# A change to a kernel

A Trainium2 kernel in raw Bass. Each change is traced through the code before it is run; then its result is given, and at the end why.

## The kernel

This version passes the check below. Parts that the changes do not touch are left out, as marked.

~~~python
from contextlib import ExitStack
import concourse.bass as bass
from concourse import mybir
F32 = mybir.dt.float32
FR = mybir.dt.float32r
BF16 = mybir.dt.bfloat16
F16 = mybir.dt.float16
I32 = mybir.dt.int32
U32 = mybir.dt.uint32
ALU = mybir.AluOpType
ACT = mybir.ActivationFunctionType
AX = mybir.AxisListType
# ... lines 13 to 20 left out
def flamingo(nc, x, ctx, ctxT, gates, wqT, wkT, wvT, woT, bq, bk, bv, bo, router_w, router_b,
             w13, w2e, w1T, conv_w, conv_b, w2T, out):
    B, C, D = ctx.shape
    T = x.shape[0]
    S = T // B
    KD = D // P
    NT = T // P
    TB = S // P
# ... lines 29 to 32 left out
    E = router_w.shape[2]
# ... lines 34 to 53 left out
    with ExitStack() as top:
# ... lines 55 to 59 left out
        gate = keep("gate", [P, 2, NT], F32)
# ... lines 61 to 83 left out
        n.S = S
        n.SCALE = SCALE
        n.T = T
        n.TB = TB
# ... lines 88 to 95 left out
        n.gate = gate
# ... lines 97 to 130 left out
def attention(nc, n):
    B, C, D, S, KD, NT, TB, HD, H, HG, NG, E = n.B, n.C, n.D, n.S, n.KD, n.NT, n.TB, n.HD, n.H, n.HG, n.NG, n.E
# ... lines 133 to 136 left out
    with ExitStack() as ctx:
        def sb(name, shape, dt, c=ctx):
            return c.enter_context(nc.sbuf_tensor(name, shape, dt))
        def sem(name, c=ctx):
            return c.enter_context(nc.semaphore(name))
# ... lines 142 to 153 left out
        with ExitStack() as c1:
# ... lines 155 to 199 left out
            def _(act):
                for s, h, (q, v) in zip(srcs, his, loaded):
                    act.wait_ge(q, v)
                    act.activation(h, s, ACT.Copy).then_inc(hi_done, 1)
# ... lines 204 to 206 left out
            def _(dve):
# ... lines 208 to 215 left out
                for half_b in range(2):
                    for m in range(NG):
                        dve.wait_ge(kv_full, use + 1)
                        bs = slice(half_b * B // 2, (half_b + 1) * B // 2)
                        dve.tensor_scalar(kc[:, bs, m, :],
                                          kv_ps[use % 4][:, 0:B // 2 * C].rearrange("p (b c) -> p b c", c=C),
                                          bk_s[:, m:m + 1], None, ALU.add).then_inc(kv_free, 1)
                        use += 1
                for b in range(B):
                    dve.wait_ge(kv_full, use + 1)
                    dve.tensor_tensor(vc[:, b], kv_ps[use % 4][0:C, :], bv_s[:], ALU.add).then_inc(kv_free, 1)
# ... lines 227 to 230 left out
                dve.tensor_scalar(bo_t[:], bo_s[:], tg[:, 0:1], None, ALU.mult)
# ... lines 232 to 368 left out
        def _(pool):
            def rstd(mv_sem, count, mv, ve, rs, out_sem, tmp_count):
                pool.wait_ge(mv_sem, count)
                pool.tensor_tensor(ve[:], mv[:, :, 1], eps[:], ALU.add).then_inc(rs_tmp, 1)
                pool.wait_ge(rs_tmp, tmp_count)
                pool.tensor_tensor(rs[:], ve[:], half[:], ALU.pow).then_inc(out_sem, 1)
            def run(s, b, mid, back, front, par=None):
# ... lines 376 to 379 left out
                if back:
                    pool.wait_ge(xres_in, s * 16)
                    for j in range(2):
                        pool.tensor_tensor(xres[:, j], xres[:, j], bo_t[:], ALU.add).then_inc(xb_done, 1)
# ... lines 384 to 389 left out
            def normalise(s, j):
                pool.wait_ge(ri_done, s * 2 + j + 1)
                pool.tensor_tensor(prob[:, j], prob[:, j], ri[:, j].unsqueeze(2).to_broadcast([P, H, C]),
                                   ALU.mult).then_inc(p_done, 1)
            whole(pool, run)
        @block.scalar
        def _(act):
            def hi(full, count, done, dst, src):
                act.wait_ge(full, count)
                act.activation(dst, src, ACT.Copy).then_inc(done, 1)
            def run(s, b, mid, back, front, par=None):
# ... lines 401 to 403 left out
                def keys(b):
                    for i in range(HG):
                        q = slice(i * HD, (i + 1) * HD)
                        act.activation(kbd[q, 0, :, i * C:(i + 1) * C], kc_heads(q, b),
                                       ACT.Copy).then_inc(bd_hi, 1)
                def tcopy(u, dst, done, parts=P):
                    i = t[u]
                    act.wait_ge(t_full, tb + i + 1)
                    act.activation(dst, t_ps[0:parts, i % 2].rearrange("p (a b) -> p a b", b=P), ACT.Copy).then_inc(done, 1)
                def exps(j):
                    for pair in range(2):
                        act.wait_ge(s_sub, s * 4 + 2 * j + pair + 1)
                        g = slice(pair * H // 2, (pair + 1) * H // 2)
                        act.activation(prob[:, j, g], prob[:, j, g], ACT.Exp, scale=n.SCALE).then_inc(e_done, 1)
                if mid:
                    exps(0)
                if back:
                    for i, u in enumerate(("o0", "o1")):
                        act.wait_ge(m_full, mb + m[u] + 1)
                        act.activation(oT[:, 0, 2 * i:2 * i + 2], m_ps[:, m[u] % 2].rearrange("p (a b) -> p a b", b=W2),
                                       ACT.Copy).then_inc(m_hi, 1)
                if mid and par == 0:
                    act.activation(vb[:], vc[:, ds(b, 1), :].rearrange("c o d -> c (o d)"), ACT.Copy).then_inc(v_done, 1)
# ... lines 427 to 447 left out
        def _(dve):
            def run(s, b, mid, back, front, par=None):
# ... lines 450 to 467 left out
                def softmax_in(j):
                    for pair in range(2):
# ... lines 470 to 473 left out
                        dve.tensor_reduce(mxp, sc, AX.X, ALU.max).then_inc(mx_done, 1)
# ... lines 475 to 477 left out
                def softmax_sum(j):
                    dve.wait_ge(e_done, s * 4 + 2 * j + 2)
                    dve.tensor_reduce(sm[:, j], prob[:, j], AX.X, ALU.add).then_inc(sum_done, 1)
# ... lines 481 to 496 left out
                if front:
                    dve.wait_ge(rs1_done, s + 2)
                    for j in range(2):
                        dve.tensor_scalar(xn[:, j], xin[:, j], mv1[:, j, 0:1], rs1[:, j:j + 1], ALU.subtract,
                                          ALU.mult).then_inc(xn_done, 1)
# ... lines 502 to 512 left out
                if back:
# ... lines 514 to 516 left out
                    for j in range(2):
                        u = f"w{j}"
                        dve.wait_ge(m_full, mb + m[u] + 1)
                        dve.scalar_tensor_tensor(out=x1[:, j], in0=m_ps[:, m[u] % 2], scalar=tg[:, 0:1], in1=xres[:, j],
                                                 op0=ALU.mult, op1=ALU.add).then_inc(m_free, 1)
# ... lines 522 to 529 left out
                if back:
# ... lines 531 to 533 left out
                    for j in range(2):
                        dve.tensor_scalar(xn2[:, j], x1[:, j], mv2[:, j, 0:1], rs2[:, j:j + 1], ALU.subtract,
                                          ALU.mult).then_inc(xn2_done, 1)
                for i in range(2):
                    if front:
                        u = f"q{i}"
                        for g in range(2):
                            dve.wait_ge(m_hi, hb + (2 if back else 0) + 2 * i + 2)
                            ins = dve.scalar_tensor_tensor(
                                out=qT[:, 1 - par, 1, 2 * i + g], in0=m_ps[:, m[u] % 2, g * W2:(g + 1) * W2],
                                scalar=bq_s[:, 2 * i + g:2 * i + g + 1], in1=qT[:, 1 - par, 0, 2 * i + g].bitcast(F32),
                                op0=ALU.add, op1=ALU.subtract)
                        ins.then_inc(m_free, 1)
# ... lines 547 to 551 left out
                if back:
                    for j in range(2):
                        u = f"r{j}"
                        dve.wait_ge(m_full, mb + m[u] + 1)
                        dve.tensor_tensor(logits[:, ds((s - 1) * 2 + j, 1), :].rearrange("p o e -> p (o e)"),
                                          m_ps[:, m[u] % 2, 0:E], rb[:], ALU.add).then_inc(m_free, 1)
# ... lines 558 to 664 left out
def experts(nc, n):
    NT, E, KD, D, KH, HID, NSH, NE = n.NT, n.E, n.KD, n.D, n.KH, n.HID, n.NSH, n.NE
    MT, MAXT, DH = n.MIN_TILES, n.MAXT, n.DH
    ident, logits, gate, slot, tg, mean = n.ident, n.logits, n.gate, n.slot, n.tg, n.mean
# ... lines 669 to 676 left out
    with ExitStack() as ctx:
        def sb(name, shape, dt):
            return ctx.enter_context(nc.sbuf_tensor("e_" + name, shape, dt))
        def sem(name):
            return ctx.enter_context(nc.semaphore("e_" + name))
# ... lines 682 to 690 left out
        before = sb("before", [P, P], BF16)
# ... lines 692 to 868 left out
        def _(act):
            act.wait_ge(dif_done, 1)
            act.activation(ex[:], dif[:], ACT.Exp).then_inc(ex_done, 1)
            def shared(t, last=False):
# ... lines 873 to 878 left out
                act.activation(hT[:, 0], h_ps[:], ACT.Copy).then_inc(h_hi, 1)
# ... lines 880 to 890 left out
            def routed(r, lead, last):
# ... lines 892 to 899 left out
                act.activation(hT[:, 0, 0:KH], h_ps[:, 0:KH], ACT.Copy).then_inc(h_hi, 1)
            def x_high(g):
                act.wait_ge(x_full, g + 1)
                act.activation(xeT[:, 0], x_ps[:], ACT.Copy).then_inc(x_hi, 1)
            def y_copy(r):
# ... lines 905 to 907 left out
                act.activation(ye[:], y_ps[:], ACT.Copy).then_inc(y_copied, 1)
# ... lines 909 to 932 left out
            for e in range(NSH):
                act.wait_ge(ws_in[e], 32)
                act.activation(w[:, e, 0], wraw[:, e], ACT.Copy).then_inc(ws_hi, 1)
# ... lines 936 to 964 left out
        def _(dve):
            steps = [0]
            def then(ins):
                steps[0] += 1
                ins.then_inc(route, 1)
                dve.wait_ge(route, steps[0])
            for t in range(NT):
                ins = dve.max(top8[:, t], logits[:, t])
            then(ins)
            for t in range(NT):
                ins = dve.max_index(idx8[:, t], top8[:, t], logits[:, t])
            then(ins)
# ... lines 977 to 979 left out
            for s in range(2):
                ins = dve.tensor_tensor(hot[:, s], idx[:, s].unsqueeze(2).to_broadcast([P, NT, E]),
                                        iota_e[:].unsqueeze(1).to_broadcast([P, NT, E]), ALU.is_equal)
            then(ins)
            dve.tensor_tensor(chosen[:], hot[:, 0], hot[:, 1], ALU.add).then_inc(chosen_done, 1)
            dve.wait_ge(counted, 1)
            then(dve.tensor_copy(tot[:], r_ps[:, 1].rearrange("p (t e) -> p e t", e=E)))
            for e in range(E):
                ins = dve.tensor_tensor_scan(cum[:, e], onesf[:], tot[:, e], 0.0, ALU.mult, ALU.add)
            then(ins)
            then(dve.tensor_tensor(big[:], cum[:, :, NT - 1:NT].to_broadcast([P, E, NT]),
                                   iota_t[:].unsqueeze(1).to_broadcast([P, E, NT]), ALU.is_gt))
            then(dve.tensor_reduce(tiles[:], big[:], AX.X, ALU.add))
            then(dve.tensor_scalar(tiles[:], tiles[:], float(MT), None, ALU.max))
            then(dve.tensor_tensor_scan(tcum[:], onesf[:, 0:E], tiles[:], 0.0, ALU.mult, ALU.add))
# ... lines 995 to 998 left out
            then(dve.scalar_tensor_tensor(out=base[:], in0=first[:, 0:E].unsqueeze(2).to_broadcast([P, E, NT]),
                                          scalar=float(P), in1=base[:], op0=ALU.mult, op1=ALU.add))
            then(dve.tensor_tensor(pos[:], r_ps[:, 0].rearrange("p (t e) -> p t e", e=E),
                                   base[:].rearrange("p e t -> p t e"), ALU.add))
            for s in range(2):
                ins = dve.tensor_tensor(sel[:, s], hot[:, s], pos[:], ALU.mult)
            then(ins)
            then(dve.tensor_reduce(posf[:], sel[:], AX.X, ALU.add))
            dve.tensor_copy(slot[:], posf[:]).then_inc(slot_done, 1)
            dve.wait_ge(ex_done, 1)
            then(dve.tensor_scalar(den[:], ex[:], 1.0, None, ALU.add))
            then(dve.reciprocal(den[:], den[:]))
            then(dve.tensor_scalar(gate[:, 0], den[:], tg[:, 2:3], None, ALU.mult))
            then(dve.tensor_tensor(gate[:, 1], gate[:, 0], ex[:], ALU.mult))
# ... lines 1013 to 1015 left out
            def shared(t, lead=True, last=False):
                for i in range(NSH):
                    dve.wait_ge(sg_done, t * NSH + i + 1)
                    dve.tensor_tensor(hh[:, i], u_ps[:, i, HID:2 * HID], sg[:, i], ALU.mult).then_inc(hh_done, 1)
# ... lines 1020 to 1028 left out
            def add_shared(t):
# ... lines 1030 to 1033 left out
                dve.scalar_tensor_tensor(out=x2[:], in0=y_ps[:], scalar=tg[:, 2:3], in1=xr[:], op0=ALU.mult,
                                         op1=ALU.add).then_inc(x2_done, 1)
            def routed(r, last):
                g = r + NT
                dve.wait_ge(sg_done, g + NT * (NSH - 1) + 1)
                dve.tensor_tensor(hh[:, 0], u_ps[:, 0, HID:2 * HID], sg[:, 0], ALU.mult).then_inc(hh_done, 1)
# ... lines 1040 to 1044 left out
            def quantise(c):
# ... lines 1046 to 1048 left out
                dve.tensor_scalar(raw, raw, inv[:, i:i + 1], MAGIC, ALU.mult, ALU.add).then_inc(fq_steps, 1)
# ... lines 1050 to 1063 left out
            dve.tensor_reduce(inv[:], s_ps[:, 0:2 * NC].rearrange("p (i c) -> p i c", c=NC), AX.X, ALU.add).then_inc(mean_steps, 1)
            dve.wait_ge(mean_steps, 1)
            dve.tensor_scalar(mean[:], inv[:], 1.0 / (D * DH), EPS_Q, ALU.mult, ALU.max).then_inc(mean_steps, 1)
# ... lines 1067 to 1156 left out
                pe.wait_ge(w_ready, q + 1)
                if q == 0:
                    routed(0, ring)
                    routed(1, ring, ring)
                    pe.wait_ge(bounds_done, 1)
                    first_tile = 2
                else:
                    first_tile = bound(pe, q)
                    routed(first_tile, ring, (ring - 1) % WB)
                    first_tile = first_tile + 1
                end = bound(pe, q + 1)
                final = q == E - 1
                with pe.Fori(first_tile, end - 1 if final else end) as r:
                    routed(r, ring, ring)
                if final:
                    routed(end - 1, ring, ring, True)
                    pe.wait_ge(y_copied, end - 1)
                    down(end + (NT - 1), (ring,))
def tail(nc, n):
    B, C, S, D, KD, TB, DH, KF = n.B, n.C, n.S, n.D, n.KD, n.TB, n.DH, n.KF
    ident, tg, gate, slot = n.ident, n.tg, n.gate, n.slot
    RING = 4
    HB = 2
    XB = 4
    OFFSET = 1536.0
    ROUND = MAGIC + float(0x6600)
    with ExitStack() as ctx:
        def sb(name, shape, dt=F32):
            return ctx.enter_context(nc.sbuf_tensor("t_" + name, shape, dt))
        def sem(name):
            return ctx.enter_context(nc.semaphore("t_" + name))
        def psum(name, shape):
            return ctx.enter_context(nc.psum_tensor("t_" + name, shape, F32))
        w1q = sb("w1q", [P, KD, DH], FR)
        w2q = sb("w2q", [P, KF, D], BF16)
        cwr = sb("cwr", [P, KF, 3])
        cw = sb("cw", [P, KF, 3])
        cb = sb("cb", [P, KF])
        g2 = sb("g2", [P, 1])
        wsum = sb("wsum", [P, D], BF16)
        lift = sb("lift", [P, P], BF16)
        half = sb("half", [P, TB])
        eps = sb("eps", [P, TB])
        X = sb("x", [P, XB, TB, D])
        y = sb("y", [P, 4, D])
        craw = sb("craw", [C, 2, D])
        ctraw = sb("ctraw", [P, 2, KD, C])
        xw = sb("xw", [P, TB, D])
        xT = sb("xT", [P, TB, KD, P])
        pr = sb("pr", [P, TB, C])
        prT = sb("prT", [C, TB, P])
        st = sb("st", [P, 2, TB, 6])
        mv = sb("mv", [P, 2, TB, 2])
        ve = sb("ve", [P, 2, TB])
        rs = sb("rs", [P, 2, TB])
        nmr = sb("nmr", [P, 2, TB])
        nm = sb("nm", [P, TB])
        su = sb("su", [P, TB])
        ri = sb("ri", [P, TB])
        rt = sb("rt", [P, TB])
        ax = sb("ax", [P, TB])
        axi = sb("axi", [P, TB])
        sc = sb("sc", [P, TB])
        dq = sb("dq", [P, TB])
        xdT = sb("xdT", [P, 2, KD, TB, P], FR)
        h = sb("h", [P, HB, KF // 2, S, 2])
        am = sb("am", [P, 2, S])
        srow = sb("srow", [P, S])
        mx = sb("mx", [P, TB])
        mxc = sb("mxc", [P, TB])
        mi = sb("mi", [P, TB])
        s2 = sb("s2", [P, TB])
        d2 = sb("d2", [P, 2, TB])
        f_ps = psum("f_ps", [P, RING, 512])
        o_ps = psum("o_ps", [P, 2, D])
        q_ps = psum("q_ps", [P, 2, TB, P])
        x2_in = [sem(f"x2_in{i}") for i in range(XB)]
        y_in = [sem("y_in0"), sem("y_in1")]
        ctx_in = [sem("ctx_in0"), sem("ctx_in1")]
        cw_in = sem("cw_in")
# ... lines 1237 to 1243 stand in the diff
        mv1_done = sem("mv1_done")
        mv2_done = sem("mv2_done")
        rstd_steps = sem("rstd_steps")
        nmr1_done = sem("nmr1_done")
        nmr2_done = sem("nmr2_done")
        xn_done = sem("xn_done")
        xt_full = sem("xt_full")
        xt_copied = sem("xt_copied")
        s_full = sem("s_full")
        nm_done = sem("nm_done")
        e_done = sem("e_done")
        p_full = sem("p_full")
        p_copied = sem("p_copied")
        ri_done = sem("ri_done")
        rt_done = sem("rt_done")
        o_full = sem("o_full")
        x3_done = sem("x3_done")
        x4_done = sem("x4_done")
        ax_steps = sem("ax_steps")
        sc_done = sem("sc_done")
        q_done = sem("q_done")
        xd_done = sem("xd_done")
        xdt_full = sem("xdt_full")
        xdt_hi = sem("xdt_hi")
        xdt_lo = sem("xdt_lo")
        wsum_steps = sem("wsum_steps")
        f_full = sem("f_full")
        mid_tap = sem("mid_tap")
        prev_tap = sem("prev_tap")
        conv_done = sem("conv_done")
        h_done = sem("h_done")
        max_done = sem("max_done")
        amt_full = sem("amt_full")
        scale_steps = sem("scale_steps")
        row_full = sem("row_full")
        row_done = sem("row_done")
        u_done = sem("u_done")
        hq_done = sem("hq_done")
        y_full = sem("y_full")
        y_done = sem("y_done")
        out_done = sem("out_done")
        assert KF == 16 and TB == RING == XB and B >= 4
        def whole(run):
            for s in range(-2, B + 2):
                run(s, 0 <= s - 2, 0 <= s - 1 < B, 0 <= s < B, 0 <= s + 1 < B, s + 2 < B)
        f_uses, o_uses = [], []
        for s in range(-2, B + 2):
            if 2 <= s <= B:
                o_uses += [("y", s - 2, j) for j in range(TB)]
            if 0 <= s + 1 < B:
                f_uses += [("x", s + 1, j) for j in range(TB)]
                o_uses += [("o", s + 1, j) for j in range(TB)]
            if 0 <= s < B:
                f_uses += [("f", s, m) for m in range(KF)]
            if 0 <= s + 1 < B:
                f_uses += [("d", s + 1, j) for j in range(TB)]
        f_at = {u: i for i, u in enumerate(f_uses)}
        o_at = {u: i for i, u in enumerate(o_uses)}
        def f_bank(*use):
            return f_ps[:, f_at[use] % RING]
        def f_tiles(*use):
            return f_bank(*use).rearrange("p (k t) -> p k t", t=P)
        def o_bank(*use):
            return o_ps[:, o_at[use] % 2]
        def last_reader(kind, b, j):
            if kind == "f":
                return conv_done, b * KF + j + 1
            return {"x": xt_copied, "d": xdt_lo, "y": y_done, "o": x3_done}[kind], b * TB + j + 1
        halves = h[:].bitcast(F16)
        def tile(b, m):
            return h[:, b % HB, m // 2, :, m % 2]
        def rounded(b, k, j):
            return halves[:, b % HB, k // 2, j * P:(j + 1) * P, 2 * (k % 2)]
        lifts = {0: (3,), 1: (4,), 2: (5,), 3: (6,), 4: (7,), 5: (8,), 6: (9,), 12: (10,), 13: (11,), 14: (12,), 15: (13, 14, 15)}
        block = ctx.enter_context(nc.Block())
        @block.sync
        def _(sp):
            def load(b):
                sp.dma_start(X[:, b % XB], n.tile_rows(n.x2_d, b * TB, TB)).then_inc(x2_in[b % XB], 16)
            def load_ctx(b):
                sp.dma_start(craw[:, b % 2], n.ctx[b]).then_inc(ctx_in[b % 2], 16)
                sp.dma_start(ctraw[:, b % 2], n.ctxT[:, :, b * C:(b + 1) * C]).then_inc(ctx_in[b % 2], 16)
            def run(s, down, quant, up, cross, comb_next):
                if down:
                    sp.wait_ge(y_done, (s - 1) * TB)
                    sp.dma_start(n.tile_rows(n.out, (s - 2) * TB, TB), X[:, (s - 2) % XB]).then_inc(out_done, 16)
                if comb_next:
                    if s + 2 >= XB:
                        sp.wait_ge(out_done, (s - 1) * 16)
                    load(s + 2)
                    if s >= 0:
                        sp.wait_ge(o_full, (s + 1) * TB)
                    load_ctx(s + 2)
                if s == -2:
                    sp.dma_start(cwr[:], n.conv_w).then_inc(cw_in, 16)
                    sp.dma_start(cb[:], n.conv_b).then_inc(cw_in, 16)
                    sp.dma_start(w2q[:].rearrange("p k f -> p (k f)"), n.w2q_d[:, :]).then_inc(w2_in, 16)
            whole(run)
            sp.wait_ge(out_done, B * 16)
        @block.gpsimd
        def _(pool):
            rstds = [0]
            def gather(b, j):
                for i in range(2):
# ... lines 1348 to 1361 stand in the diff
            def rstd(which, mv_sem, b, done):
                pool.wait_ge(mv_sem, (b + 1) * TB)
                pool.tensor_tensor(ve[:, which], mv[:, which, :, 1], eps[:], ALU.add).then_inc(rstd_steps, 1)
                pool.wait_ge(rstd_steps, rstds[0] + 1)
                pool.tensor_tensor(rs[:, which], ve[:, which], half[:], ALU.pow).then_inc(rstd_steps, 1)
                pool.wait_ge(rstd_steps, rstds[0] + 2)
                pool.tensor_tensor(ve[:, which], mv[:, which, :, 0], rs[:, which], ALU.mult).then_inc(rstd_steps, 1)
                pool.wait_ge(rstd_steps, rstds[0] + 3)
                pool.tensor_scalar(nmr[:, which], ve[:, which], -1.0, None, ALU.mult).then_inc(done, 1)
                rstds[0] += 3
            def column_sums():
                part = h[:, 1, 0:2].rearrange("p a t w -> p (a t w)").bitcast(BF16).rearrange("p (e d) -> p e d", d=D)
                pool.wait_ge(w2_in, 16)
                pool.tensor_tensor(part[:, 0:8], w2q[:, 0:8], w2q[:, 8:16], ALU.add).then_inc(wsum_steps, 1)
                pool.wait_ge(wsum_steps, 1)
                pool.tensor_tensor(part[:, 0:4], part[:, 0:4], part[:, 4:8], ALU.add).then_inc(wsum_steps, 1)
                pool.wait_ge(wsum_steps, 2)
                pool.tensor_tensor(part[:, 0:2], part[:, 0:2], part[:, 2:4], ALU.add).then_inc(wsum_steps, 1)
                pool.wait_ge(wsum_steps, 3)
                pool.tensor_tensor(wsum[:], part[:, 0], part[:, 1], ALU.add).then_inc(wsum_steps, 1)
            def run(s, down, quant, up, cross, comb_next):
                def products(first, last):
                    for m in range(first, last):
                        ht = tile(s - 1, m)
                        pool.tensor_tensor(ht, ht, srow[:], ALU.mult).then_inc(u_done, 1)
                if s == 0:
                    column_sums()
                if quant and up:
# ... lines 1390 to 1407 stand in the diff
                    rstd(0, mv1_done, s + 2, nmr1_done)
            pool.memset(half[:], -0.5)
            pool.memset(eps[:], EPS_LN)
            pool.memset(lift[:], -OFFSET)
            for j in range(2):
                gather(0, j)
            pool.dma_start(w1q[:].rearrange("p k f -> p (k f)"), n.w1q_d[:, :]).then_inc(w1_in, 16)
            pool.wait_ge(cw_in, 32)
            pool.tensor_scalar(cw[:], cwr[:], n.mean[:, 0:1], None, ALU.mult).then_inc(cw_done, 1)
            pool.tensor_scalar(g2[:], n.mean[:, 1:2], tg[:, 3:4], 1.0 / 127.0, ALU.mult, ALU.mult).then_inc(cw_done, 1)
            whole(run)
        @block.scalar
        def _(act):
            def run(s, down, quant, up, cross, comb_next):
                def silu(m):
                    act.wait_ge(conv_done, s * KF + m + 1)
                    ht = tile(s, m)
                    act.activation(ht, ht, ACT.Silu).then_inc(h_done, 1)
                def lift_tile(m):
                    act.wait_ge(u_done, (s - 1) * KF + m + 1)
                    ht = tile(s - 1, m)
                    act.activation(ht, ht, ACT.Copy, bias=ROUND).then_inc(hq_done, 1)
                def scale_row():
                    act.wait_ge(row_full, s)
# ... lines 1432 to 1444 stand in the diff
                    if b >= 1:
                        act.wait_ge(xdt_full, b * TB)
                    for j in range(TB):
                        act.activation(xw[:, j], X[:, b % XB, j], ACT.Identity, bias=nmr[:, 0, j:j + 1],
                                       scale=rs[:, 0, j:j + 1]).then_inc(xn_done, 1)
                    for j in range(TB):
                        act.wait_ge(xt_full, b * TB + j + 1)
                        act.activation(xT[:, j], f_tiles("x", b, j), ACT.Copy).then_inc(xt_copied, 1)
                if quant:
                    scale_row()
                    if up:
                        for m in range(3):
                            lift_tile(m)
                if cross:
                    act.wait_ge(nm_done, b + 1)
                    for j in range(TB):
                        act.activation(pr[:, j], q_ps[:, 1, j, 0:C], ACT.Exp, bias=nm[:, j:j + 1],
                                       accum_out=su[:, j:j + 1]).then_inc(e_done, 1)
                if up and s >= 2:
                    act.wait_ge(y_full, (s - 1) * TB)
                if up and s == 0:
                    act.wait_ge(cw_done, 2)
                if up and s == 1:
                    act.wait_ge(wsum_steps, 4)
                for m in range(KF):
                    if up:
                        act.wait_ge(f_full, s * KF + m + 1)
                        act.activation(tile(s, m), f_bank("f", s, m), ACT.Identity, bias=cb[:, m:m + 1],
                                       scale=cw[:, m, 1:2]).then_inc(mid_tap, 1)
                        if m >= 1:
                            silu(m - 1)
                    if cross and m == 1:
                        act.wait_ge(p_full, b + 1)
                        act.activation(prT[:], q_ps[0:C, 0], ACT.Copy).then_inc(p_copied, 1)
# ... lines 1479 to 1486 stand in the diff
                            act.activation(xw[:, j], X[:, b % XB, j], ACT.Identity, bias=nmr[:, 1, j:j + 1],
                                           scale=rs[:, 1, j:j + 1]).then_inc(x4_done, 1)
                    if cross and m == 10:
                        act.wait_ge(sc_done, b + 1)
                        for j in range(TB):
                            act.activation(xw[:, j], xw[:, j], ACT.Copy, bias=MAGIC,
                                           scale=sc[:, j:j + 1]).then_inc(q_done, 1)
                if up:
                    silu(KF - 1)
                elif quant:
                    for m in range(KF):
                        lift_tile(m)
                if cross:
                    for j in range(TB):
                        act.wait_ge(xdt_full, b * TB + j + 1)
                        act.activation(xdT[:, 0, :, j], f_tiles("d", b, j), ACT.Copy).then_inc(xdt_hi, 1)
            whole(run)
        @block.vector
        def _(dve):
            stats = [0]
            def aggregate(which, first, done):
                for j in range(TB):
                    hold(dve, st_done, first + j + 1, n.passed_dve)
                    dve.bn_aggr(mv[:, which, j], st[:, which, j]).then_inc(done, 1)
            def run(s, down, quant, up, cross, comb_next):
                b = s + 1
                def outputs(j):
                    t = (s - 2) * TB + j
                    dve.wait_ge(y_full, t + 1)
                    acc = o_bank("y", s - 2, j) if s <= B else f_ps[:, j]
                    xb = X[:, (s - 2) % XB, j]
                    dve.scalar_tensor_tensor(out=xb, in0=acc, scalar=d2[:, s % 2, j:j + 1], in1=xb,
                                             op0=ALU.mult, op1=ALU.add).then_inc(y_done, 1)
                def token_scales():
                    dve.wait_ge(amt_full, s)
                    dve.tensor_reduce(mx[:], q_ps[:].rearrange("p i j t -> p j i t"), AX.XY, ALU.max).then_inc(scale_steps, 1)
                    dve.wait_ge(scale_steps, s * 4 - 3)
                    dve.tensor_scalar(mxc[:], mx[:], EPS_Q, None, ALU.max).then_inc(scale_steps, 1)
                    dve.wait_ge(scale_steps, s * 4 - 2)
                    dve.reciprocal(mi[:], mxc[:]).then_inc(scale_steps, 1)
                    if s == 1:
                        dve.wait_ge(cw_done, 2)
                    dve.tensor_scalar(d2[:, (s - 1) % 2], mxc[:], g2[:], None, ALU.mult)
                    dve.wait_ge(scale_steps, s * 4 - 1)
                    dve.tensor_scalar(s2[:], mi[:], 127.0, None, ALU.mult).then_inc(scale_steps, 1)
                def taps(m):
                    u = s * KF + m
                    f, ht = f_bank("f", s, m), tile(s, m)
                    dve.wait_ge(mid_tap, u + 1)
                    dve.scalar_tensor_tensor(out=ht[:, 1:S], in0=f[:, 0:S - 1], scalar=cw[:, m, 0:1], in1=ht[:, 1:S],
                                             op0=ALU.mult, op1=ALU.add).then_inc(prev_tap, 1)
                    dve.wait_ge(prev_tap, u + 1)
                    dve.scalar_tensor_tensor(out=ht[:, 0:S - 1], in0=f[:, 1:S], scalar=cw[:, m, 2:3], in1=ht[:, 0:S - 1],
                                             op0=ALU.mult, op1=ALU.add).then_inc(conv_done, 1)
                def half_max(i):
                    dve.wait_ge(h_done, s * KF + (i + 1) * KF // 2)
                    if s >= 1:
                        dve.wait_ge(amt_full, s)
                    src = h[:, s % HB, i * KF // 4:(i + 1) * KF // 4]
                    dve.tensor_reduce(am[:, i], src.rearrange("p i t w -> p t i w"), AX.XY, ALU.max,
                                      apply_absolute_value=True).then_inc(max_done, 1)
                def fused(j):
                    t = b * TB + j
                    xb = X[:, b % XB, j]
                    dve.wait_ge(o_full, t + 1)
                    dve.scalar_tensor_tensor(out=xb, in0=o_bank("o", b, j), scalar=rt[:, j:j + 1], in1=xb,
                                             op0=ALU.mult, op1=ALU.add).then_inc(x3_done, 1)
                    dve.wait_ge(x3_done, t + 1)
                    dve.bn_stats(st[:, 1, j], xb).then_inc(st_done, 1)
                    stats[0] += 1
                def row_max(j):
                    dve.wait_ge(x4_done, b * TB + j + 1)
                    dve.tensor_reduce(ax[:, j:j + 1], xw[:, j], AX.X, ALU.max, apply_absolute_value=True).then_inc(ax_steps, 1)
                def row_scales():
                    dve.wait_ge(ax_steps, b * (TB + 2) + TB)
                    dve.tensor_scalar(ax[:], ax[:], EPS_Q, None, ALU.max).then_inc(ax_steps, 1)
                    dve.wait_ge(ax_steps, b * (TB + 2) + TB + 1)
                    dve.reciprocal(axi[:], ax[:]).then_inc(ax_steps, 1)
                    dve.tensor_scalar(dq[:], ax[:], 1.0 / 127.0, None, ALU.mult)
                    dve.wait_ge(ax_steps, b * (TB + 2) + TB + 2)
                    dve.tensor_scalar(sc[:], axi[:], 127.0, None, ALU.mult).then_inc(sc_done, 1)
                def low(j):
# ... lines 1569 to 1574 stand in the diff
                if quant:
                    token_scales()
                if down and (up or not quant):
                    outputs(2)
                    outputs(3)
                if cross:
                    dve.wait_ge(s_full, b + 1)
                    dve.tensor_reduce(nm[:], q_ps[:, 1, :, 0:C], AX.X, ALU.max, negate=True).then_inc(nm_done, 1)
                for m in range(KF):
                    if up:
                        taps(m)
                    if cross and m == 0:
                        dve.wait_ge(e_done, b * TB + TB)
                        dve.reciprocal(ri[:], su[:]).then_inc(ri_done, 1)
                        dve.wait_ge(ri_done, b + 1)
                        dve.tensor_scalar(rt[:], ri[:], tg[:, 1:2], None, ALU.mult).then_inc(rt_done, 1)
                        dve.wait_ge(rt_done, b + 1)
                    if cross and m in (2, 4):
                        fused(m - 2)
                        fused(m - 1)
                    if cross and m == 4:
                        aggregate(1, stats[0] - TB, mv2_done)
                    if cross and m in (7, 8):
                        row_max(2 * m - 14)
                        row_max(2 * m - 13)
                    if cross and m == 8:
# ... lines 1601 to 1606 stand in the diff
                        ht = tile(s - 1, m)
                        dve.tensor_tensor(ht, ht, srow[:], ALU.mult).then_inc(u_done, 1)
                        if m in (3, 7):
                            outputs(2 + m // 4)
                if comb_next:
                    for j in range(TB):
                        dve.wait_ge(comb, (s + 2) * TB + j + 1)
                        dve.bn_stats(st[:, 0, j], X[:, (s + 2) % XB, j]).then_inc(st_done, 1)
                    stats[0] += TB
                    aggregate(0, stats[0] - TB, mv1_done)
                if cross:
                    low(0)
                if up:
                    half_max(1)
                if cross:
                    for j in range(1, TB):
                        low(j)
            whole(run)
        @block.tensor
        def _(pe):
            def empty(uses, at, use):
                if at[use] >= (RING if uses is f_uses else 2):
                    pe.wait_ge(*last_reader(*uses[at[use] - (RING if uses is f_uses else 2)]))
            def run(s, down, quant, up, cross, comb_next):
                b = s + 1
                def down_tile(j):
                    if j == 0:
                        pe.wait_ge(hq_done, (s - 1) * KF)
                        if s == 2:
                            pe.wait_ge(wsum_steps, 4)
                    empty(o_uses, o_at, ("y", s - 2, j))
                    acc = o_bank("y", s - 2, j)
                    pe.matmul(acc, lift[:], wsum[:], start=True, stop=False)
                    for k in range(KF):
                        mm = pe.matmul(acc, rounded(s - 2, k, j), w2q[:, k, :], start=False, stop=(k == KF - 1))
                    mm.then_inc(y_full, 1)
                def down_all():
                    for j in range(TB):
                        pe.matmul(f_ps[:, j], lift[:], wsum[:], start=True, stop=False)
                    for k in range(KF):
                        pe.wait_ge(hq_done, (s - 2) * KF + k + 1)
                        for j in range(TB):
                            mm = pe.matmul(f_ps[:, j], rounded(s - 2, k, j), w2q[:, k, :], start=False, stop=(k == KF - 1))
                            if k == KF - 1:
                                mm.then_inc(y_full, 1)
                def up_tile(m):
                    if m == 0:
                        pe.wait_ge(xdt_lo, (s + 1) * TB)
                        if s == 0:
                            pe.wait_ge(w1_in, 16)
                    empty(f_uses, f_at, ("f", s, m))
                    for k in range(KD):
                        for part in range(2):
                            mm = pe.matmul(f_bank("f", s, m), w1q[:, k, m * P:(m + 1) * P], xdT[:, part, k],
                                           start=(k == 0 and part == 0), stop=(k == KD - 1 and part == 1))
                    mm.then_inc(f_full, 1)
                def max_transposes():
                    pe.wait_ge(max_done, s * 2)
                    pe.wait_ge(p_copied, min(s + 1, B))
                    if s > 1:
                        pe.wait_ge(row_done, s - 1)
                    for i in range(2):
                        for j in range(TB):
                            mm = pe.transpose(q_ps[:, i, j], am[:, i, j * P:(j + 1) * P], ident[:])
                    mm.then_inc(amt_full, 1)
                def scale_row():
                    pe.wait_ge(scale_steps, s * 4)
                    for j in range(TB):
                        mm = pe.matmul(q_ps[:, 0, j], s2[:, j:j + 1].to_broadcast([P, P]), ident[:], start=True, stop=True)
                    mm.then_inc(row_full, 1)
                def normed_transposes():
                    for j in range(TB):
                        pe.wait_ge(xn_done, b * TB + j + 1)
                        empty(f_uses, f_at, ("x", b, j))
                        for k in range(KD):
                            mm = pe.transpose(f_tiles("x", b, j)[:, k], xw[:, j, k * P:(k + 1) * P], ident[:])
                        mm.then_inc(xt_full, 1)
                def scores():
                    pe.wait_ge(ctx_in[b % 2], b // 2 * 32 + 32)
                    if b >= 1:
# ... lines 1687 to 1740 left out
def kernel(x, ctx_1024, g_xattn, g_ffn, L0_xattn_Wq, L0_xattn_bq, L0_xattn_Wk, L0_xattn_bk, L0_xattn_Wv,
# ... lines 1742 to 1753 left out
    B, S, D = x.shape
# ... lines 1755 to 1758 left out
    ins = {
# ... lines 1760 to 1782 left out
    for name, a in ins.items():
# ... lines 1784 to 1790 left out
~~~

## The check

Each version is built for the chip and then run in the instruction-level simulator with its race detector on. The run must end, and the outputs must be finite and agree with the reference within bounds. A version can fail by a data race, a semaphore race, a deadlock, NaN or inf, wrong values, a read of memory that it has not written, or a refusal by the build. The simulator fills memory that was never written with NaN and refuses most reads of bytes that still belong to an earlier tile. The race detector takes semaphore waits and drains, with what follows from them, as order. Queue order serves between TensorE's matmuls and transposes, except in the row-tile case below; on another engine it does not order a compute instruction's write after an earlier compute instruction's read, whatever the distance. It also counts as data races, when nothing orders them, two engines on one PSUM bank and 32-partition quadrant, reads included; two matmuls from different row tiles of one tiling mode into one bank and quadrant; and two Pool instructions in which different Q7 cores both read or both write the same 16 partitions, the cores being counted from each operand's start partition. A wait on an engine's compute instruction covers its earlier compute instructions. Most reads of SBUF or PSUM bytes last written under another tensor's name are refused, padding included.

## Change 1, to the kernel above

~~~diff
--- before.py
+++ after.py
@@ -1237,7 +1237,6 @@
         w1_in = sem("w1_in")
         w2_in = sem("w2_in")
         cw_done = sem("cw_done")
-        gated = sem("gated")
         comb_first = sem("comb_first")
         comb = sem("comb")
         st_done = sem("st_done")
@@ -1348,14 +1347,8 @@
                     pool.indirect_dma_start(out=y[:, 2 * (j % 2) + i], out_offset=None, in_=n.ys_d[:, :],
                                             in_offset=bass.IndirectOffsetOnAxis(ap=slot[:, i, b * TB + j:b * TB + j + 1],
                                                                                 axis=0)).then_inc(y_in[j % 2], 16)
-            def combine(b, j):
+            def fetch_next(b, j):
                 t = b * TB + j
-                xb = X[:, b % XB, j]
-                pool.wait_ge(gated, t + 1)
-                pool.wait_ge(x2_in[b % XB], 16 * (b // XB + 1))
-                pool.tensor_tensor(xb, xb, y[:, 2 * (j % 2)], ALU.add).then_inc(comb_first, 1)
-                pool.wait_ge(comb_first, t + 1)
-                pool.tensor_tensor(xb, xb, y[:, 2 * (j % 2) + 1], ALU.add).then_inc(comb, 1)
                 if t + 2 < B * TB:
                     hold(pool, comb, t + 1, n.passed_pool)
                     gather((t + 2) // TB, (t + 2) % TB)
@@ -1390,18 +1383,18 @@
                     pool.wait_ge(row_done, s)
                     products(0, 10)
                 if comb_next:
-                    combine(s + 2, 0)
-                    combine(s + 2, 1)
+                    fetch_next(s + 2, 0)
+                    fetch_next(s + 2, 1)
                 if cross:
                     rstd(1, mv2_done, s + 1, nmr2_done)
-                if comb_next:
-                    combine(s + 2, 2)
-                    combine(s + 2, 3)
                 if cross:
                     for j in range(TB):
                         pool.wait_ge(q_done, (s + 1) * TB + j + 1)
                         pool.tensor_scalar(xw[:, j], xw[:, j], MAGIC, dq[:, j:j + 1], ALU.subtract,
                                            ALU.mult).then_inc(xd_done, 1)
+                if comb_next:
+                    fetch_next(s + 2, 2)
+                    fetch_next(s + 2, 3)
                 if quant and up:
                     products(10, KF)
                 if comb_next:
@@ -1432,13 +1425,6 @@
                     if s > 1:
                         act.wait_ge(u_done, (s - 1) * KF)
                     act.activation(srow[:], q_ps[:, 0], ACT.Copy).then_inc(row_done, 1)
-                def gate_experts(j):
-                    t = (s + 2) * TB + j
-                    act.wait_ge(y_in[j % 2], 32 * (t // 2 + 1))
-                    for i in range(2):
-                        yb = y[:, 2 * (j % 2) + i]
-                        ins = act.activation(yb, yb, ACT.Copy, scale=gate[:, i, t:t + 1])
-                    ins.then_inc(gated, 1)
                 b = s + 1
                 if cross:
                     act.wait_ge(nmr1_done, b + 1)
@@ -1479,8 +1465,6 @@
                     if quant and up:
                         for r in lifts.get(m, ()):
                             lift_tile(r)
-                    if comb_next and m in (2, 3, 5, 6):
-                        gate_experts(m - 2 if m < 4 else m - 3)
                     if cross and m == 7:
                         act.wait_ge(nmr2_done, b + 1)
                         for j in range(TB):
@@ -1569,6 +1553,16 @@
                     dve.wait_ge(xdt_hi, b * TB + j + 1)
                     dve.tensor_tensor(xdT[:, 1, :, j], f_tiles("d", b, j), xdT[:, 0, :, j].bitcast(F32),
                                       ALU.subtract).then_inc(xdt_lo, 1)
+                def combine(j):
+                    t = (s + 2) * TB + j
+                    xb = X[:, (s + 2) % XB, j]
+                    dve.wait_ge(y_in[j % 2], 32 * (t // 2 + 1))
+                    dve.wait_ge(x2_in[(s + 2) % XB], 16 * ((s + 2) // XB + 1))
+                    dve.scalar_tensor_tensor(out=xb, in0=y[:, 2 * (j % 2)], scalar=gate[:, 0, t:t + 1], in1=xb,
+                                             op0=ALU.mult, op1=ALU.add).then_inc(comb_first, 1)
+                    dve.wait_ge(comb_first, t + 1)
+                    dve.scalar_tensor_tensor(out=xb, in0=y[:, 2 * (j % 2) + 1], scalar=gate[:, 1, t:t + 1], in1=xb,
+                                             op0=ALU.mult, op1=ALU.add).then_inc(comb, 1)
                 if down:
                     outputs(0)
                     outputs(1)
@@ -1601,6 +1595,8 @@
                         row_scales()
                     if up and m == 10:
                         half_max(0)
+                    if comb_next and m in (5, 6, 12, 13):
+                        combine(m - 5 if m < 7 else m - 10)
                 if quant and not up:
                     dve.wait_ge(row_done, s)
                     for m in range(KF):
~~~

### Trace

1. Hunks in order.
 - The semaphore `gated` is dropped; `comb_first` and `comb` stay.
 - Pool's `combine(b, j)` becomes `fetch_next(b, j)`: both adds and their waits go; the `hold` on `comb` and the gather into `y` stay.
 - Pool's `run`: calls for j = 0, 1 stay in place; calls for j = 2, 3 move behind the `xd_done` loop, still ahead of `products(10, KF)`.
 - ACT loses `gate_experts` and its call at m = 2, 3, 5, 6.
 - DVE gains `combine(j)`, two `scalar_tensor_tensor` on `y`, `gate`, `X`, incrementing `comb_first` and `comb`.
 - DVE's m loop calls it at m = 5, 6, 12, 13 for j = 0, 1, 2, 3.

2. Waits removed with the old blocks: ACT's `y_in` wait, Pool's `gated`, `x2_in` and `comb_first` waits. DVE now has `dve.wait_ge(y_in[j % 2], 32 * (t // 2 + 1))`, the `x2_in` wait with the same value as before, and `dve.wait_ge(comb_first, t + 1)`. Nothing else printed waits on `gated`, so its removal leaves no stale wait.

3. Operands. `y` and `X` are F32 [P, D] slices in SBUF and `gate` is F32 `[P, 2, NT]`, so `gate[:, i, t:t + 1]` is a [P, 1] scalar, legal on DVE. All start at partition 0. The `gate` bytes come from `then(dve.tensor_scalar(gate[:, 0], ...` and `then(dve.tensor_tensor(gate[:, 1], ...`, and `then` waits on each result. Legal and written.

4. Could a gather overwrite `y` while DVE reads it? The gather for t + 2 reuses the two `y` rows of t. `hold(pool, comb, t + 1, n.passed_pool)` precedes it, and `comb` reaches t + 1 upon DVE's second operation, which follows the first through `comb_first`. The body of `hold` is left out; the reading taken is that it waits for the given value. For `y_in[0]`, t = 0 needs 32 and t = 2 needs 64; the second pair of gathers starts only after comb 1, so no increment from a later pair can meet an earlier wait.

5. Could `X` be reused early? `load(s + 2)` waits `out_done` at (s - 1) * 16 once s + 2 reaches 4, and `combine` waits for that load. `bn_stats` waits `comb` at (s + 2) * TB + j + 1. Ordered.

6. First trips. At s = -2 only `comb_next` is true. DVE at m = 5 combines t = 0 once the first gathers land; Pool passes comb 1 and gathers t = 2; m = 6 likewise gives t = 3; m = 12, 13 take t = 2, 3; Pool then gathers t = 4, 5. DVE's `aggregate` raises `mv1_done` and Pool's `rstd(0, ...)` passes.
 At s = -1 `cross` is added. Pool's new order is j = 0, 1 (comb from DVE m = 5, 6), `rstd(1)` (mv2 from m = 4), then `q_done`. ACT issues q at m = 10 after `sc_done`, which DVE gives at m = 8. Then j = 2, 3 wait on DVE m = 12, 13. No cycle there.
 At s = 0 `up` is added but `quant` is false, so ACT runs no `lift_tile` in the loop. DVE's `taps(13)` needs `mid_tap` 14, which ACT reaches without any `u_done` wait. No cycle.

7. At s = 1 `quant`, `up`, `cross` and `comb_next` can all hold, so `lifts` comes into play. Pool runs `products(0, 10)`, raising `u_done` to 10. The `fetch_next` calls for b = 3, j = 0, 1 are t = 12, 13 and wait comb 13 and 14.
 Does ACT reach m = 6 meanwhile? lifts 3 to 9 at m = 0 to 6 need `u_done` at most 10, all available. DVE therefore reaches its combines at m = 5 and 6, and Pool goes on to `rstd(1)` and the `xd_done` loop, fed at ACT m = 10.

8. Next Pool meets `fetch_next(3, 2)`, t = 14, and `fetch_next(3, 3)`, t = 15, ahead of `products(10, KF)`. The guard is `if t + 2 < B * TB`. With B = 4 the limit is 16 and neither 16 nor 17 passes, so no hold is made. With B above 4 both hold: Pool waits comb 15, then comb 16.
 comb 16 comes from DVE's `combine(3)` at m = 13. DVE issues it after `taps(13)`, whose `dve.wait_ge(mid_tap, u + 1)` with u = 29 asks for 30.
 `mid_tap` 30 is ACT's activation at m = 13. Before that, at m = 12, ACT runs `lift_tile(10)`, from `12: (10,)`, which does `act.wait_ge(u_done, (s - 1) * KF + m + 1)`, that is `u_done` ≥ 11.
 `u_done` 11 is the first product of `products(10, KF)`, which sits behind Pool's hold on comb 16.
 The circle is: ACT at lift 10 → Pool products(10) → Pool hold on comb 16 → DVE combine(3) → DVE taps(13) → ACT mid tap 13 → ACT lift 10. DVE can reach comb 15 at m = 12, since `mid_tap` 29 precedes the lift, but comb 16 is unreachable.

9. Does any other instruction raise `u_done`? DVE's `dve.tensor_tensor(ht, ht, srow[:], ALU.mult).then_inc(u_done, 1)` stands under `quant and not up`, which is false at s = 1. In the old order the j = 2, 3 combines depended on ACT's gating at m = 5, 6, before any lift beyond 9, so no such circle existed.

10. Is B above 4? The shapes are left out; the assert allows `B >= 4`. Code such as `if s + 2 >= XB: sp.wait_ge(out_done, ...)`, under `comb_next`, and `16 * (b // XB + 1)` only has effect when B exceeds XB = 4. The key projection also splits the batch in halves of `B // 2 * C` columns; `craw` puts C on partitions, so C ≤ 128, and a split forced by a 512-column bank would need B above 4. This is strong evidence, though not proof.

11. Weighing: the new DVE reads and writes are ordered by `y_in`, `x2_in`, `comb_first` and `comb`, so no race was found. The circle in steps 7 to 9 occurs on every schedule at s = 1 if B exceeds 4. The forecast is a hang in which ACT, Pool and DVE wait on one another; only B = 4 would spare it.

Verdict before the run: it deadlocks (chance of passing: 5 in 100).

### Result

The version failed with a data race.

~~~text
RaceCondition: Single-core race (core 0)
READ(t_eps) without proper synchronization with prior op WRITE(t_eps) which is Pool instruction #318, but this READ is only synchronized with Pool instructions through #316.
Prior Instruction I-6142 :  PL Memset out=[dt.float32@t_eps_set:[[4, 128], [1, 4]]] mode=Const constant=925353388 
Current Instruction I-6193 :  PL TensorTensor wait:S[t_mv1_done]>=4 out=[dt.float32@t_ve_set:[[8, 128], [1, 4]]] in=[dt.float32@t_mv_set+1:[[16, 128], [2, 4]], dt.float32@t_eps_set:[[4, 128], [1, 4]]] op=AluOpType.add  update:S[t_rstd_steps]++1
~~~

## Trying a fix

Pool #318 is `pool.memset(eps[:], EPS_LN)`; the current instruction is the first add in `rstd(0, mv1_done, ...)`, whose wait is `mv1_done` 4. Pool is known finished only through #316. Formerly Pool's own add raised `comb_first` and `pool.wait_ge(comb_first, t + 1)` covered the memsets. The change moved both to DVE; `comb` and `mv1_done` now report DVE work, and queue order does not count. Pool must wait on a Pool instruction behind the memsets: `cw_done` 2, once before `whole(run)`, suffices. `half` is read behind `rstd_steps`, `lift` behind `wsum_steps`, so neither needs more. Step 8's circle is separate and lies later, at s = 1: `products(10, KF)` must precede the hold for j = 3; the calls for j = 2, 3 move behind it.

~~~diff
--- before.py
+++ after.py
@@ -1393,9 +1393,9 @@
                         pool.tensor_scalar(xw[:, j], xw[:, j], MAGIC, dq[:, j:j + 1], ALU.subtract,
                                            ALU.mult).then_inc(xd_done, 1)
+                if quant and up:
+                    products(10, KF)
                 if comb_next:
                     fetch_next(s + 2, 2)
                     fetch_next(s + 2, 3)
-                if quant and up:
-                    products(10, KF)
                 if comb_next:
                     rstd(0, mv1_done, s + 2, nmr1_done)
@@ -1409,4 +1409,5 @@
             pool.tensor_scalar(cw[:], cwr[:], n.mean[:, 0:1], None, ALU.mult).then_inc(cw_done, 1)
             pool.tensor_scalar(g2[:], n.mean[:, 1:2], tg[:, 3:4], 1.0 / 127.0, ALU.mult, ALU.mult).then_inc(cw_done, 1)
+            pool.wait_ge(cw_done, 2)
             whole(run)
         @block.scalar
~~~

Reaching `cw_done` 2 requires both Pool operations behind the memsets, so `eps` is ordered before its first read; no later increment disturbs the count. With `products(10, KF)` first, ACT's lift 10 gets `u_done` 11, `mid_tap` 30 follows, and DVE reaches comb 16. The moved gathers serve only the next batch's j = 0, 1. The left-out body of `hold`, now waiting on DVE's count, is the main remaining risk. A pass is likely. Chance of passing: 85 in 100.

The patched version passed the check.

The run confirms the `eps` repair in the simulator (not run on a chip); it does not test the moved calls alone, and their circle needs B above 4, which no printed line gives. Of `comb` and `mv1_done`, only `comb` changed engines: DVE's `bn_aggr` raised `mv1_done` before too. The wait also covers `cw` and `g2`; the same wait, or a drain, just before the first `rstd` would serve.

## Why change 1 failed

The deciding rule is the check's: semaphore waits and drains give order, and a wait on an engine's compute instruction covers that engine's earlier compute instructions. Before the change, Pool's wait on its own add protected the setup writes as a side effect. So did its wait on `mv1_done`, because DVE raised that after waiting for Pool's `comb`. A wait on a DVE instruction covers DVE's earlier work and what DVE itself waited for; on the printed lines that now includes DMAs and DVE's own work, but no Pool compute instruction behind the memsets.

On a chip harm is unlikely. Both operands start at partition 0, so each Q7 core reads what it wrote itself. The Trainium skill's GPSIMD reference says that a core starts the next instruction after finishing its share of the last, and warns of stale reads across cores. Not run.

The trace in hindsight. Step 6 stopped short: "Pool's `rstd(0, ...)` passes" checked only that `mv1_done` arrives, not what orders the read of `eps`. Step 2 listed the lost `comb_first` wait but did not ask what else it ordered. Step 11's "no race was found" rested on the DVE accesses only. Its forecast and the verdict named the wrong failure, and "only B = 4 would spare it" is false: the race at s = -2 does not depend on B. The printed memsets carry no increment, and with the old `combine` gone Pool has no printed wait on its own work before that read, so, with `hold` read as in step 4, the race could be seen beforehand.

The circle of steps 7 to 9 recounts correctly: `mid_tap` 30, `u_done` 11, comb 16. It needs s = 1 and B above 4, which step 10 argued but could not prove, and it rests on the reading of `hold` in step 4. It was not run, because the race at s = -2 stopped the version first. The patched version does not have it: `products(10, KF)` now precedes `fetch_next(s + 2, 2)`.

To carry over. When work moves off an engine, list the waits, on any engine, that counted its increments and now are gone or count another engine's. Then check each earlier write that those waits covered, such as a memset, against its first reader, even on the same engine.
